# A change to a kernel

A Trainium2 kernel in Tile for eight cores. Each change is traced through the code before it is run; then its result is given, and at the end why.

## The inputs

From the reference program:

~~~python
kernel_name = 'mk_adaln_d1_jaxref_r4_f95c16'
~~~

The reference program's inputs, by name, type and shape, before any split over the cores:

~~~text
L0_attn_u: bfloat16 [1, 2048, 512]
L0_attn_in_proj_w: bfloat16 [2320, 512]
L0_attn_conv_w: bfloat16 [1280, 4]
L0_attn_conv_b: bfloat16 [1280]
L0_attn_dt_bias: bfloat16 [16]
L0_attn_A_log: bfloat16 [16]
L0_attn_D_skip: bfloat16 [16]
L0_attn_norm_w: bfloat16 [1024]
L0_attn_out_proj_w: bfloat16 [512, 1024]
L0_ffn_w_gate: bfloat16 [512, 2048]
L0_ffn_w_up: bfloat16 [512, 2048]
L0_ffn_w_down: bfloat16 [2048, 512]
L0_c: bfloat16 [1, 512]
L0_wmod: bfloat16 [512, 3072]
~~~

## The kernel

This version passes the check below. Parts that the changes do not touch are left out, as marked.

~~~python
import numpy as np
import concourse.bass as bass
import concourse.tile as tile
from concourse import mybir
from concourse.replica_groups import PhysicalAddress, get_dma_mask_from_physical, logical_to_physical_core_id
import ml_dtypes
BF = mybir.dt.bfloat16
F32 = mybir.dt.float32
AF = mybir.ActivationFunctionType
OP = mybir.AluOpType
ALL = [list(range(8))]
def input_shard_spec():
    return {}
def _consts():
    i = np.arange(128)
    ident = np.eye(128)
    neg = np.where(i[None, :] < i[:, None], -1e30, 0.0)
    q, a = i // 16, i % 16
    mk = ((a[:, None] == a[None, :]) & (q[:, None] < q[None, :])).astype(np.float64)
    id3 = np.zeros((128, 16))
    for h in range(16):
        id3[[h, 64 + h, 96 + h], h] = 1.0
    tri = (i[:, None] <= i[None, :]).astype(np.float64)
    cb = np.concatenate([ident, tri, neg, mk, id3], axis=1).astype(ml_dtypes.bfloat16)
    j8 = np.arange(8)
    aw = np.concatenate([q[None, :] < j8[:, None], j8[:, None] < j8[None, :]], axis=1).astype(np.float32)
    s3 = np.zeros((24, 8), np.float32)
    for r in range(8):
        s3[3 * r:3 * r + 3, r] = 1.0
    return cb, aw, s3
def kernel(tc, ins, outs):
    nc = tc.nc
    V, S, G, T, SP = nc.vector, nc.scalar, nc.gpsimd, nc.tensor, nc.sync
# ... lines 34 to 38 left out
    cb_d = nc.inline_tensor(cbn, "const_bf")
# ... lines 40 to 44 left out
    with es:
        cp = es.enter_context(tc.tile_pool(name="cp", bufs=1))
        ep_es = contextlib.ExitStack()
        ep = ep_es.enter_context(tc.tile_pool(name="ep", bufs=1, side="right"))
        pp = es.enter_context(tc.tile_pool(name="pp", bufs=6, space=bass.MemoryType.PSUM))
        pa = es.enter_context(tc.tile_pool(name="pa", bufs=2, space=bass.MemoryType.PSUM))
        def ps(dt=F32, n=512):
            return pp.tile([128, n], dt, tag="b", name="psb")
        def pacc():
            return pa.tile([128, 512], F32, tag="a", name="psa")
        es.enter_context(tc.manual_schedule())
        XTa = cp.tile([128, 8, 2, 128], BF, name="XTa")
        XTb = cp.tile([128, 8, 2, 128], BF, name="XTb")
        ZT = cp.tile([128, 8, 4, 128], BF, name="ZT")
        woT = cp.tile([128, 8, 512], BF, name="woT")
        mall = cp.tile([24, 256], F32, name="mall")
        dall = cp.tile([8, 16], F32, name="dall")
        Sx = cp.tile([128, 1024], BF, name="Sx")
        Pin = cp.tile([128, 1024], BF, name="Pin")
        every = cp.tile([128, 2, 8, 512], BF, name="every")
# ... lines 65 to 67 left out
        sem_i = [0]
        def bcast(dst, src, **pat):
            sem = cc.sems[sem_i[0]]
            sem_i[0] += 1
            inc = cc.remote_dma_broadcast_einops(dst, src, remote_sem=sem, **pat)
            cc.wait_inc(sem, inc, acquire=[dst])
        ccol = cp.tile([128, 4], BF, name="ccol")
        wm = cp.tile([128, 4, 256], BF, name="wm")
        cb = cp.tile([128, 528], BF, name="cb")
        ident, neg, mk, id3 = cb[:, 0:128], cb[:, 256:384], cb[:, 384:512], cb[:, 512:528]
        cwr = cp.tile([10, 512], BF, name="cwr")
        hv = cp.tile([128, 3, 16], BF, name="hv")
        wn = cp.tile([128, 4, 512], BF, name="wn")
        wnd = cp.tile([16, 512], BF, name="wnd")
        xm = cp.tile([128, 2, 512], BF, name="xm")
        xh = cp.tile([128, 512], BF, name="xh")
        nz = cp.tile([128, 1], F32, name="nz")
        s3 = cp.tile([24, 8], F32, name="s3")
        aw = cp.tile([8, 136], F32, name="aw")
        cbr = cp.tile([1, 1280], BF, name="cbr")
        nw = cp.tile([128, 1], BF, name="nw")
        won = cp.tile([128, 4, 128], BF, name="won")
        wg = cp.tile([128, 4, 2048], BF, name="wg")
        wu = cp.tile([128, 4, 2048], BF, name="wu")
        wd = cp.tile([128, 16, 512], BF, name="wd")
        wma = wd[:, 0:8, :].rearrange("p (k x) d -> p k (x d)", k=4)
        wmod = ins["L0_wmod"]
        S.preload_act_table_set("natural_log_exp_and_others")
        S.dma_start(ccol[:], ins["L0_c"][0, :].rearrange("(k p) -> p k", p=128))
        SP.dma_start(cb[:, 0:128], cb_d[:, 0:128])
        G.dma_start(cwr[:], ins["L0_attn_conv_w"][:, :].rearrange("(t p) k -> t (p k)", p=128))
        G.dma_start(hv[:, 0, :], ins["L0_attn_dt_bias"][:].partition_broadcast(128))
        G.dma_start(hv[:, 1, :], ins["L0_attn_A_log"][:].partition_broadcast(128))
        G.dma_start(cb[:, 128:528], cb_d[:, 128:528])
        G.dma_start(hv[:, 2, :], ins["L0_attn_D_skip"][:].partition_broadcast(128))
        G.dma_start(s3[:], s3_d[:, :])
        pid = SP.partition_id()
        V.memset(xh[:], 0.0)
        def load_wma(E, k):
            E.dma_start(wma[:, k, :], wmod[k * 128:(k + 1) * 128, 0:1024])
# ... lines 108 to 123 left out
        M0 = ep.tile([128, 16, 256], BF, name="M0")
        wup = M0[:, 0:2, :].rearrange("p h l -> p (h l)")
        V.memset(wup, 0.0)
        epsc = cp.tile([128, 1], F32, name="epsc")
        V.memset(epsc[:], 1e-5)
        ones_bf = cp.tile([128, 128], BF, name="ones_bf")
        V.memset(ones_bf[:], 1.0)
        dA3 = cp.tile([128, 2, 128], F32, name="dA3")
        V.memset(dA3[:], 0.0)
        cf = ep.tile([128, 256], F32, name="cf")
        V.memset(cf[:, 128:256], 1.0)
        TRI, TRI1, ONES = cf[:, 0:256], cf[:, 0:128], cf[:, 128:256]
        def warm(n):
            pw = pacc()
            for _ in range(n):
                T.matmul(pw[:], wup[:, 0:128], wup, start=True, stop=True)
        diag = ep.tile([128, 40, 128], BF, name="diag")
        cwf = cp.tile([128, 10, 4], F32, name="cwf")
        def mk_diag(i0, i1, eng=0):
            for i in range(i0, i1):
                w = cwf[:, i // 4, i % 4:i % 4 + 1]
                if eng != 1:
                    (V, S, G)[eng].tensor_scalar(diag[:, i, :], ident, w, None, OP.mult)
                else:
                    S.activation(diag[:, i, :], ident, AF.Copy, scale=w)
        ce = cp.tile([128, 4], F32, name="ce")
        S.activation(ce[:], ccol[:], AF.Exp, scale=-1.0)
        V.tensor_scalar(ce[:], ce[:], 1.0, None, OP.add)
        V.reciprocal(ce[:], ce[:])
        scf = cp.tile([128, 4], F32, name="scf")
        sc = cp.tile([128, 4, 3], BF, name="sc")
# ... lines 155 to 159 left out
        V.tensor_copy(sc[:, :, 2], scf[:])
        def w_transpose(src, m, dst, eng):
            p = ps(BF, 1024)
            for k in range(4):
                T.transpose(p[:, k * 128:k * 128 + m], src[:, k * 128:(k + 1) * 128], ident[0:m, 0:m])
            v = p[:, 0:512].rearrange("p (k m) -> p k m", k=4)[:, :, 0:m]
            if eng == 0:
                V.tensor_copy(dst, v)
            else:
                S.copy(dst, v)
        xTm = cp.tile([128, 4, 128], BF, name="xTm")
        zTm = cp.tile([128, 4, 128], BF, name="zTm")
        wTl = cp.tile([128, 4, 272], BF, name="wTl")
        def rsqrt(dst, src, scale=1.0):
            S.activation(dst, src, AF.Ln, bias=epsc[:, 0:1], scale=scale)
            S.activation(dst, dst, AF.Exp, scale=-0.5)
        xs = [xm[:, 0, :], xm[:, 1, :], xh[:]]
        mv = cp.tile([128, 3, 2], F32, name="l1mv")
        rs1 = cp.tile([128, 3], F32, name="l1rs")
        st = cp.tile([128, 3, 6], F32, name="l1st")
        xns = [cp.tile([128, 512], BF, name="xn%d" % i) for i in range(3)]
        mods = cp.tile([128, 24], F32, name="mods")
        modh = cp.tile([128, 8], F32, name="modh")
        sa, ca, ga = mods[:, 0:4], mods[:, 4:8], mods[:, 8:12]
        sb_, cb_, gb = mods[:, 12:16], mods[:, 16:20], mods[:, 20:24]
        warm(8)
        pcw = ps(BF, 1024)
        for k in range(4):
            T.transpose(pcw[:, k * 10:k * 10 + 10], cwr[:, k:512:4], ident[0:10, 0:10])
        V.tensor_copy(cwf[:].rearrange("p t k -> p k t"), pcw[:, 0:40].rearrange("p (k t) -> p k t", k=4))
        mk_diag(0, 4, 1)
        w_transpose(wn[:, 0, :], 128, xTm[:], 1)
        bcast(XTa[:], xTm[:, 0:2, :], repeat="R p k c -> S p R k c")
        bcast(XTb[:], xTm[:, 2:4, :], repeat="R p k c -> S p R k c")
        mk_diag(4, 10, 2)
        pmod = ps()
# ... lines 196 to 223 left out
        hT = ep.tile([128, 4, 260], BF, name="hT")
# ... lines 225 to 234 left out
        negA = cp.tile([128, 16], F32, name="negA")
        S.activation(negA[:], hv[:, 1, :], AF.Exp)
        pd = ps()
        for tt in range(2):
# ... lines 239 to 241 left out
        dtr = cp.tile([128, 2, 16], F32, name="dtr")
        dt = cp.tile([128, 2, 16], F32, name="dt")
        tmp = cp.tile([128, 2, 16], F32, name="tmpdt")
# ... lines 245 to 251 left out
        xbc = ep.tile([128, 10, 260], BF, name="xbc")
        def proj_xbc(t, eng):
            p = ps()
            for k in range(4):
                if t >= 8:
                    w = wTl[:, k, (t - 8) * 128:(t - 7) * 128]
                else:
                    w = (XTa, XTb)[k // 2][:, t, k % 2, :]
                T.matmul(p[:, 0:259], w, hT[:, k, 1:260], start=(k == 0), stop=(k == 3))
            if eng == 0:
                V.tensor_copy(xbc[:, t, 1:260], p[:, 0:259])
            else:
                S.copy(xbc[:, t, 1:260], p[:, 0:259])
        proj_xbc(8, 1)
        proj_xbc(9, 1)
        V.tensor_copy(TRI1, cb[:, 128:256])
        V.scalar_tensor_tensor(dt[:], dtr[:], 0.0, tmp[:], OP.max, OP.add)
        dA = cp.tile([128, 3, 16], F32, name="dA")
        V.scalar_tensor_tensor(dA[:, 0:2], dt[:], -1.0, negA[:].unsqueeze(1).to_broadcast([128, 2, 16]), OP.mult, OP.mult)
        V.tensor_tensor(dA[:, 2], dA[:, 0], dA[:, 1], OP.add)
        for o in (0, 64, 96):
            V.tensor_copy(dA3[:, :, o:o + 16], dA[:, 0:2])
        pde = ps()
        T.matmul(pde[:, 0:32], TRI1, dA[:, 0:2].rearrange("p t h -> p (t h)"), start=True, stop=True)
        T.matmul(pde[:, 16:48].rearrange("p (t h) -> p t h", t=2), ONES, dA[:, 0:3:2], start=False, stop=True, skip_group_check=True)
        pcs = ps()
        T.matmul(pcs[:, 0:256], dA3[:, 0, :], TRI, start=True, stop=True)
        T.matmul(pcs[:, 128:256], dA3[:, 1, :], TRI1, start=False, stop=True, skip_group_check=True)
        dtot = cp.tile([1, 16], F32, name="dtot")
        V.tensor_copy(dtot[:], pde[0:1, 32:48])
        bcast(dall[:], dtot[:], repeat="R p f -> S (R p) f")
        mrow = cp.tile([3, 256], F32, name="mrow")
        pm_ = ps()
        for k in range(4):
            T.matmul(pm_[0:3, 0:256], sc[:, k, :], wm[:, k, :], start=(k == 0), stop=(k == 3))
        S.copy(mrow[:], pm_[0:3, 0:256])
        bcast(mall[:], mrow[:], repeat="R p f -> S (R p) f")
        G.memset(wg[0:1, 0, 0:1], 0.0)
        SP.dma_start(wg[:], ins["L0_ffn_w_gate"][:, :].rearrange("(k p) i -> p k i", p=128))
        G.memset(wu[0:1, 0, 0:1], 0.0)
        SP.dma_start(wu[:], ins["L0_ffn_w_up"][:, :].rearrange("(k p) i -> p k i", p=128))
        proj_xbc(0, 1)
        proj_xbc(1, 1)
        cs3 = cp.tile([128, 256], BF, name="cs3")
        r1 = cp.tile([128, 256], F32, name="r1")
        V.tensor_copy(cs3[:], pcs[:, 0:256])
        V.tensor_tensor(r1[:], pcs[:, 0:256], cs3[:], OP.subtract)
        V.tensor_copy(cs3[64:128, :], r1[64:128, :])
        V.tensor_tensor(cs3[96:128, :], r1[96:128, :], cs3[96:128, :], OP.subtract)
        cst = cp.tile([128, 3, 16], F32, name="cst")
        V.tensor_copy(cst[:], pde[:, 0:48].rearrange("p (t h) -> p t h", t=3))
        dec = cp.tile([128, 2, 16], F32, name="dec")
        V.tensor_tensor(dec[:], cst[:, 2:3].to_broadcast([128, 2, 16]), cst[:, 0:2], OP.subtract)
        lnd = cp.tile([128, 2, 16], F32, name="lnd")
# ... lines 306 to 308 left out
        wdec = cp.tile([128, 2, 16], BF, name="wdec")
        V.tensor_tensor(wdec[:], dt[:], dec[:], OP.mult)
        V.tensor_tensor(lnd[:], lnd[:], cst[:, 0:2], OP.subtract)
        ecs = cp.tile([16, 256], BF, name="ecs")
        S.activation(ecs[:], pcs[0:16, 0:256], AF.Exp)
        cbf = cp.tile([128, 2], F32, name="cbf")
        def conv_cm(t, v):
            for k in range(4):
                T.matmul(v, diag[:, t * 4 + k, :], xbc[:, t, 1 + k:257 + k], start=(k == 0 and t == 8), stop=True, skip_group_check=True)
        def conv_tm(ts, tt, p):
            n = len(ts) * 128
            T.matmul(p[:, 0:n], ones_bf[0:1, :], cbr[:, ts[0] * 128:ts[0] * 128 + n], start=True, stop=True)
            for i, t in enumerate(ts):
                for k in range(4):
                    o = 1 + k + tt * 128
                    T.matmul(p[:, i * 128:(i + 1) * 128], xbc[:, t, o:o + 128], diag[:, t * 4 + k, :],
                             start=False, stop=True, skip_group_check=True)
        BT = cp.tile([128, 256], BF, name="BT")
        CT = cp.tile([128, 256], BF, name="CT")
        Bt = cp.tile([128, 2, 128], BF, name="Bt")
        X = ep.tile([128, 2, 1024], BF, name="X")
        Xw = ep.tile([128, 2, 1024], BF, name="Xw")
        XD = ep.tile([128, 2, 1024], BF, name="XD")
        def bc(a, n=64, h=16):
            return a.unsqueeze(2).to_broadcast([128, h, n])
        M1 = ep.tile([128, 16, 128], BF, name="M1")
        CBs = cp.tile([128, 384], BF, name="CBs")
        sz = ep.tile([128, 8, 256], BF, name="sz")
        sel2 = cp.tile([16, 8, 128], BF, name="sel2")
        def sel(h):
            return id3[:, h:h + 1].to_broadcast([128, 128])
        def seg0(i):
            p = ps()
            p3 = p[:].rearrange("p (h l) -> p h l", h=2)
            for j in range(2):
                T.matmul(p3[:, j, :], sel(2 * i + j), cs3[:], start=(j == 0), stop=True, skip_group_check=True)
            T.matmul(p3[:, :, 0:128], ident, neg.unsqueeze(1).to_broadcast([128, 2, 128]), start=False, stop=True, skip_group_check=True)
            for j in range(2):
                h = 2 * i + j
                S.activation(M0[:, h, :], p3[:, j, :], AF.Exp, bias=lnd[:, 0, h:h + 1])
        def mcb(b):
            hh = slice(4 * b, 4 * b + 4)
            V.tensor_tensor(M0[:, hh], M0[:, hh], CBs[:, 0:256].unsqueeze(1).to_broadcast([128, 4, 256]), OP.mult)
            V.tensor_tensor(M1[:, hh], M1[:, hh], CBs[:, 256:384].unsqueeze(1).to_broadcast([128, 4, 128]), OP.mult)
        def seg1(i):
            p = ps()
            p3 = p[:].rearrange("p (h l) -> p h l", h=4)
            for j in range(4):
                T.matmul(p3[:, j, :], sel(4 * i + j), cs3[:, 128:256], start=(j == 0), stop=True, skip_group_check=True)
            T.matmul(p3, ident, neg.unsqueeze(1).to_broadcast([128, 4, 128]), start=False, stop=True, skip_group_check=True)
            for j in range(4):
                h = 4 * i + j
                S.activation(M1[:, h, :], p3[:, j, :], AF.Exp, bias=lnd[:, 1, h:h + 1])
        Ay = cp.tile([128, 8, 256], BF, name="Ay")
        Gz = cp.tile([128, 8, 256], BF, name="Gz")
        def ydiag(b):
            p = ps()
            p3 = p[:].rearrange("p (c l) -> p c l", c=2)
            for c in range(2):
                t = 2 * b + c
                for tt in range(2):
                    T.matmul(p3[:, c, tt * 128:(tt + 1) * 128], XD[:, tt, t * 128:(t + 1) * 128], ident,
                             start=(c == 0 and tt == 0), stop=True, skip_group_check=True)
            for c in range(2):
                for e in range(2):
                    h = 4 * b + 2 * c + e
                    T.matmul(p3[e * 64:e * 64 + 64, c, :], X[:, 0, h * 64:h * 64 + 64], M0[:, h, :],
                             start=False, stop=True, skip_group_check=True)
                    T.matmul(p3[e * 64:e * 64 + 64, c, 128:256], X[:, 1, h * 64:h * 64 + 64], M1[:, h, :],
                             start=False, stop=True, skip_group_check=True)
            V.tensor_tensor(Ay[:, 2 * b:2 * b + 2, :], p3, sz[:, 2 * b:2 * b + 2, :], OP.mult)
        def gz(b):
            p = ps()
            p3 = p[:].rearrange("p (c l) -> p c l", c=2)
            for c in range(2):
                t = 2 * b + c
                T.matmul(p3[:, c, :], sel2[:, t, :], ecs[:], start=True, stop=True)
            gv = Gz[:, 2 * b:2 * b + 2, :]
            S.copy(gv, p3)
            V.tensor_tensor(gv, gv, sz[:, 2 * b:2 * b + 2, :], OP.mult)
        def x_mm(half, tt, p):
            conv_tm(list(range(half * 4, half * 4 + 4)), tt, p)
            return p
        def x_out(half, tt, p):
            xs_ = X[:, tt, half * 512:(half + 1) * 512]
            S.activation(xs_, p[:], AF.Silu)
            hs_ = slice(half * 8, half * 8 + 8)
            x3 = xs_.rearrange("p (h c) -> p h c", c=64)
            sl = slice(half * 512, (half + 1) * 512)
            V.tensor_tensor(Xw[:, tt, sl].rearrange("p (h c) -> p h c", c=64), x3, bc(wdec[:, tt, hs_], h=8), OP.mult)
            G.tensor_tensor(XD[:, tt, sl].rearrange("p (h c) -> p h c", c=64), x3, bc(hv[:, 2, hs_], h=8), OP.mult)
        def clip_gate(x, shape, nm):
            m = cp.tile(shape, F32, name=nm)
            V.scalar_tensor_tensor(m[:], x, -1.0, x, OP.mult, OP.max)
            V.tensor_scalar(m[:], m[:], 0.25, None, OP.max)
            s = cp.tile(shape, F32, name=nm + "s")
            V.tensor_scalar(s[:], x, 0.0, 2.0, OP.is_ge, OP.mult)
            V.scalar_tensor_tensor(m[:], s[:], -1.0, m[:], OP.add, OP.mult)
            return m
        mk_diag(32, 40, 2)
        proj_xbc(2, 0)
        proj_xbc(3, 0)
        proj_xbc(4, 0)
        seg1(0)
        proj_xbc(5, 0)
        seg1(1)
        mk_diag(10, 15)
        proj_xbc(6, 0)
        p = ps()
        p3 = p[:, 0:16].rearrange("p (r i) -> p r i", i=2)
        for i in range(2):
            T.matmul(p3[:, :, i], mall[:, i * 128:(i + 1) * 128], s3[:], start=True, stop=True)
        V.tensor_copy(mods[:, 8:24], p[:, 0:16])
        dm = cp.tile([8, 8, 16], F32, name="dm")
        V.tensor_tensor(dm[:], dall[:].unsqueeze(1).to_broadcast([8, 8, 16]),
                        aw[:, 128:136].unsqueeze(2).to_broadcast([8, 8, 16]), OP.mult)
        seg1(2)
        mk_diag(15, 20)
        proj_xbc(7, 0)
        pl = ps()
        T.matmul(pl[:, 0:128], aw[:, 0:128], dm[:].rearrange("j r h -> j (r h)"), start=True, stop=True)
        seg1(3)
        coef = cp.tile([128, 8, 16], BF, name="coef")
        S.activation(coef[:], pl[:, 0:128].rearrange("p (r h) -> p r h", r=8), AF.Exp)
        Wp = ep.tile([128, 16, 8, 16], BF, name="Wp")
        G.tensor_tensor(Wp[:], coef[:].rearrange("p r h -> p h r").unsqueeze(3).to_broadcast([128, 16, 8, 16]),
                        mk.rearrange("p (r a) -> p r a", r=8).unsqueeze(1).to_broadcast([128, 16, 8, 16]), OP.mult)
        mk_diag(20, 28)
        x00 = x_mm(0, 0, pacc())
        seg0(0)
        seg0(1)
        x01 = x_mm(0, 1, pacc())
        gac = clip_gate(ga, [128, 4], "gac")
        for t in range(4):
            V.tensor_scalar(won[:, t, :], won[:, t, :], gac[:, t:t + 1], None, OP.mult)
        nwf = cp.tile([128, 1], F32, name="nwf")
        V.tensor_copy(nwf[:], nw[:])
        seg0(2)
        seg0(3)
        wom = cp.tile([128, 512], BF, name="wom")
        p = ps(BF, 1024)
        for t in range(4):
            T.transpose(p[:, t * 128:(t + 1) * 128], won[:, t, :], ident)
        V.tensor_scalar(wom[:], p[:, 0:512], nwf[:, 0:1], None, OP.mult)
        bcast(woT[:], wom[:], repeat="R p f -> S p R f")
        p = ps()
        for i in range(2):
            T.matmul(p[:, i:i + 1], cbr[0:1, 1024 + i * 128:1152 + i * 128], ones_bf[0:1, 0:1], start=True, stop=True)
        V.tensor_copy(cbf[:], p[:, 0:2])
        seg0(4)
        seg0(5)
        V.tensor_scalar(cb_, cb_, 1.0, None, OP.add)
        gbc = clip_gate(gb, [128, 4], "gbc")
        gbB = cp.tile([128, 4, 128], BF, name="gbB")
        V.tensor_copy(gbB[:], gbc[:].unsqueeze(2).to_broadcast([128, 4, 128]))
        V.tensor_copy(sel2[:].rearrange("p t (a b) -> p (t a) b", a=2), ident[0:16, 0:16].unsqueeze(2).to_broadcast([16, 16, 64]))
        p = ps()
        for k in range(4):
            T.matmul(p[:, k * 128:(k + 1) * 128], gbB[:, k, :], ident, start=True, stop=True)
        gbr = cp.tile([128, 512], F32, name="gbr")
        V.tensor_copy(gbr[:], p[:])
        mk_diag(28, 32)
        seg0(6)
        seg0(7)
        S.preload_act_table_set("silu_and_others")
        pb = ps()
        conv_cm(8, pb[:, 0:256])
        conv_cm(9, pb[:, 256:512])
        x10 = x_mm(1, 0, ps())
        S.activation(BT[:], pb[:, 0:256], AF.Silu, bias=cbf[:, 0:1])
        S.activation(CT[:], pb[:, 256:512], AF.Silu, bias=cbf[:, 1:2])
        x_out(0, 0, x00)
        x_out(0, 1, x01)
        pt = ps(BF, 1024)
        for tt in range(2):
            T.transpose(pt[:, tt * 128:(tt + 1) * 128], BT[:, tt * 128:(tt + 1) * 128], ident)
        V.tensor_copy(Bt[:].rearrange("p t c -> p (t c)"), pt[:, 0:256])
        p = ps()
        T.matmul(p[:, 0:256], BT[:, 0:128], CT[:], start=True, stop=True)
        T.matmul(p[:, 256:384], BT[:, 128:256], CT[:, 128:256], start=True, stop=True)
        x11 = x_mm(1, 1, ps())
        V.tensor_copy(CBs[:], p[:, 0:384])
        x_out(1, 0, x10)
        x_out(1, 1, x11)
        mcb(0)
        Ssb = cp.tile([128, 1024], BF, name="Ssb")
        def zproj(b):
            p = ps()
            for t in (2 * b, 2 * b + 1):
                for k in range(4):
                    T.matmul(p[:, (t % 2) * 256:(t % 2) * 256 + 256], ZT[:, t, k, :], hT[:, k, 4:260], start=(k == 0), stop=(k == 3))
            S.activation(sz[:, 2 * b:2 * b + 2, :], p[:].rearrange("p (c l) -> p c l", c=2), AF.Silu)
        def state(half):
            p = ps()
            for tt in range(2):
                T.matmul(p[:], Bt[:, tt, :], Xw[:, tt, half * 512:(half + 1) * 512], start=(tt == 0), stop=(tt == 1))
            S.copy(Ssb[:, half * 512:(half + 1) * 512], p[:])
        state(0)
        zproj(0)
        state(1)
        bcast(Sx[:], Ssb[:], rearrange="R (S a) f -> S (R a) f")
        Pb = Ssb
        def prefix(half, eng):
            p = ps()
            for j in range(8):
                h = half * 8 + j
                T.matmul(p[:, j * 64:(j + 1) * 64], Wp[:, h, :, :].rearrange("p r a -> p (r a)"),
                         Sx[:, h * 64:(h + 1) * 64], start=True, stop=True, skip_group_check=True)
            o = Pb[:, half * 512:(half + 1) * 512]
            if eng == 0:
                V.tensor_copy(o, p[:])
            else:
                S.copy(o, p[:])
        mcb(1)
        zproj(1)
        gz(0)
        zproj(2)
        ydiag(0)
        mcb(2)
        zproj(3)
        prefix(0, 1)
        gz(1)
        prefix(1, 1)
        bcast(Pin[:], Pb[:], rearrange="R (S a) f -> S (R a) f")
        G.memset(wd[0:1, 0, 0:1], 0.0)
        SP.dma_start(wd[:].rearrange("p (g j) d -> p g j d", j=4),
                     ins["L0_ffn_w_down"][:, :].rearrange("(g p j) d -> p g j d", p=128, j=4))
        S.preload_act_table_set("natural_log_exp_and_others")
        ydiag(1)
        mcb(3)
        gz(2)
        ydiag(2)
        gz(3)
        ydiag(3)
        for i in range(16):
            G.tensor_tensor(wd[:, i, :], wd[:, i, :], gbr[:], OP.mult)
        y = cp.tile([128, 8, 256], BF, name="y")
        y2 = sz
        rms = cp.tile([128, 2], F32, name="rms")
        x2 = cp.tile([128, 2, 512], F32, name="x2")
        hT2 = cp.tile([128, 4, 256], BF, name="hT2")
        mv2 = cp.tile([128, 2, 2], F32, name="l2mv")
        rs2 = cp.tile([128, 2], F32, name="l2rs")
        st2 = cp.tile([128, 2, 6], F32, name="l2st")
        po = [None, None]
        def y_tile(tt):
            tk = slice(tt * 128, (tt + 1) * 128)
            for b in range(2):
                p = ps()
                p3 = p[:].rearrange("p (c l) -> p c l", c=4)
                for c in range(4):
                    t = 4 * b + c
                    T.matmul(p3[:, c, :], Pin[:, t * 128:(t + 1) * 128], CT[:, tk], start=True, stop=True)
                yb = y[:, 4 * b:4 * b + 4, tk]
                V.tensor_tensor(yb, p3, Gz[:, 4 * b:4 * b + 4, tk], OP.mult)
                V.tensor_tensor(yb, yb, Ay[:, 4 * b:4 * b + 4, tk], OP.add)
        pm = [None, None]
        def sq_tile(tt):
            tk = slice(tt * 128, (tt + 1) * 128)
            pm[tt] = ps()
            for b in range(2):
                S.activation(y2[:, 4 * b:4 * b + 4, tk], y[:, 4 * b:4 * b + 4, tk], AF.Square)
        def o_tile(tt):
            tk = slice(tt * 128, (tt + 1) * 128)
            po[tt] = ps()
            def om(ts):
                for t in ts:
                    T.matmul(po[tt][:], y[:, t, tk], woT[:, t, :], start=(t == 0), stop=(t == 7))
            om(range(6))
            for t in range(8):
                T.matmul(pm[tt][:, 0:1], y2[:, t, tk], ones_bf[:, 0:1], start=(t == 0), stop=(t == 7))
            om(range(6, 8))
            rsqrt(rms[:, tt:tt + 1], pm[tt][:, 0:1], scale=1.0 / 1024)
        def x2_stt(tt):
            V.scalar_tensor_tensor(x2[:, tt, :], po[tt][:], rms[:, tt:tt + 1], xm[:, tt, :], OP.mult, OP.add)
        def x2_stat(tt):
            V.bn_stats(st2[:, tt, :], x2[:, tt, :])
            V.bn_aggr(mv2[:, tt, :], st2[:, tt, :])
            rsqrt(rs2[:, tt:tt + 1], mv2[:, tt, 1:2])
        def x2_norm(tt):
            V.tensor_scalar(xns[tt][:], x2[:, tt, :], mv2[:, tt, 0:1], rs2[:, tt:tt + 1], OP.subtract, OP.mult)
        def h2_tile(tt):
            p = ps(BF, 1024)
            for k in range(4):
                T.transpose(p[:, k * 128:(k + 1) * 128], xns[tt][:, k * 128:(k + 1) * 128], ident)
            for k in range(4):
                d = hT2[:, k, tt * 128:(tt + 1) * 128]
                if k < 2 or tt:
                    V.tensor_scalar(d, p[:, k * 128:(k + 1) * 128], cb_[:, k:k + 1], sb_[:, k:k + 1], OP.mult, OP.add)
                else:
                    S.activation(d, p[:, k * 128:(k + 1) * 128], AF.Identity, bias=sb_[:, k:k + 1], scale=cb_[:, k:k + 1])
# ... lines 600 to 615 left out
        wk = es.enter_context(tc.tile_pool(name="wk", bufs=3, side="right", reuse_waits="tile"))
        lp = es.enter_context(tc.tile_pool(name="lp", bufs=1, side="right", reuse_waits="tile"))
        hs = lp.tile([128, 2, 16, 128], BF, name="hs")
        fin = lp.tile([128, 2, 512], BF, name="fin")
        fo = lp.tile([128, 2, 512], F32, name="fo")
        def gu_mm(tt, g):
            tk = slice(tt * 128, (tt + 1) * 128)
            r = []
            for w in (wg, wu):
                p = ps()
                for j in range(4):
                    c0 = g * 512 + j
                    for k in range(4):
                        T.matmul(p[:, j * 128:(j + 1) * 128], w[:, k, c0:c0 + 509:4], hT2[:, k, tk],
                                 start=(k == 0), stop=(k == 3))
                r.append(p[:].rearrange("p (j l) -> p j l", j=4))
            return r
        unit = {}
        def front(tt, g, pgu):
            u_ = unit[tt, g] = tuple(wk.tile([128, 4, 128], BF, name=n) for n in ("h", "sg", "ub"))
            S.activation(u_[1][:], pgu[0], AF.Silu)
            S.copy(u_[2][:], pgu[1])
        def mid(tt, g):
            h, sg, ub = unit[tt, g]
            V.tensor_tensor(h[:], ub[:], sg[:], OP.mult)
            S.activation(sg[:], h[:], AF.Abs)
        cmp_ = {}
        def back1(tt, g):
            a = unit[tt, g][1]
            c1 = wk.tile([128, 3, 128], BF, name="c1")
            c2 = wk.tile([128, 2, 128], BF, name="c2")
            c3 = wk.tile([128, 128], BF, name="c3")
            w = wk.tile([128, 4, 128], BF, name="w")
            V.tensor_tensor(c1[:], a[:, 0:3], a[:, 1:4], OP.is_ge)
            V.tensor_tensor(c2[:], a[:, 0:2], a[:, 2:4], OP.is_ge)
            V.tensor_tensor(c3[:], a[:, 0], a[:, 3], OP.is_ge)
            cmp_[tt, g] = c1, c2, c3, w
        def sums(tt, g, E):
            c1, c2, c3, w = cmp_[tt, g]
            E.tensor_tensor(w[:, 0:2], c1[:, 0:2], c2[:], OP.add)
            E.tensor_tensor(w[:, 2:4], c1[:, 1:3], c2[:], OP.add)
        def back2(tt, g):
            h = unit[tt, g][0]
            c1, c2, c3, w = cmp_[tt, g]
            V.tensor_tensor(w[:, 0:4:3], w[:, 0:4:3], c3[:].unsqueeze(1).to_broadcast([128, 2, 128]), OP.add)
            V.tensor_tensor(w[:, 1:3], w[:, 1:3], c1[:, 0:3:2], OP.subtract)
            for j, (op, thr) in enumerate([(OP.is_ge, 2.0), (OP.is_ge, 1.0), (OP.is_le, 0.0), (OP.is_le, 1.0)]):
                V.scalar_tensor_tensor(hs[:, tt, g * 4 + j], w[:, j], thr, h[:, j], op, OP.mult)
        def down(tt, gs, acc, c=slice(0, 512)):
            for g in gs:
                for j in range(4):
                    i = g * 4 + j
                    T.matmul(acc[:, c], hs[:, tt, i, :], wd[:, i, c], start=(i == 0), stop=(i == 15), skip_group_check=True)
        def finish(tt, acc, c=slice(0, 512)):
            V.tensor_tensor(fin[:, tt, c], acc[:, c], x2[:, tt, c], OP.add)
# ... lines 671 to 723 left out
~~~

## The check

Each version is built for the chip and then run in the instruction-level simulator with its race detector on. The run must end, and the outputs must be finite and agree with the reference within bounds. A version can fail by a data race, a semaphore race, a deadlock, NaN or inf, wrong values, a read of memory that it has not written, or a refusal by the build. The simulator fills memory that was never written with NaN and refuses most reads of bytes that still belong to an earlier tile. Tile gives a tile its slot at its first write; tiles of one tag take their slots in the order in which the code first writes them, while other ready work may be reordered; a deadlock over slots is found when the kernel is built.

## Change 1, to the kernel above

~~~diff
--- before.py
+++ after.py
@@ -14,14 +14,13 @@
 def _consts():
     i = np.arange(128)
     ident = np.eye(128)
-    neg = np.where(i[None, :] < i[:, None], -1e30, 0.0)
     q, a = i // 16, i % 16
     mk = ((a[:, None] == a[None, :]) & (q[:, None] < q[None, :])).astype(np.float64)
     id3 = np.zeros((128, 16))
     for h in range(16):
         id3[[h, 64 + h, 96 + h], h] = 1.0
     tri = (i[:, None] <= i[None, :]).astype(np.float64)
-    cb = np.concatenate([ident, tri, neg, mk, id3], axis=1).astype(ml_dtypes.bfloat16)
+    cb = np.concatenate([ident, tri, mk, id3], axis=1).astype(ml_dtypes.bfloat16)
     j8 = np.arange(8)
     aw = np.concatenate([q[None, :] < j8[:, None], j8[:, None] < j8[None, :]], axis=1).astype(np.float32)
     s3 = np.zeros((24, 8), np.float32)
@@ -73,8 +72,8 @@
             cc.wait_inc(sem, inc, acquire=[dst])
         ccol = cp.tile([128, 4], BF, name="ccol")
         wm = cp.tile([128, 4, 256], BF, name="wm")
-        cb = cp.tile([128, 528], BF, name="cb")
-        ident, neg, mk, id3 = cb[:, 0:128], cb[:, 256:384], cb[:, 384:512], cb[:, 512:528]
+        cb = cp.tile([128, 400], BF, name="cb")
+        ident, mk, id3 = cb[:, 0:128], cb[:, 256:384], cb[:, 384:400]
         cwr = cp.tile([10, 512], BF, name="cwr")
         hv = cp.tile([128, 3, 16], BF, name="hv")
         wn = cp.tile([128, 4, 512], BF, name="wn")
@@ -98,7 +97,7 @@
         G.dma_start(cwr[:], ins["L0_attn_conv_w"][:, :].rearrange("(t p) k -> t (p k)", p=128))
         G.dma_start(hv[:, 0, :], ins["L0_attn_dt_bias"][:].partition_broadcast(128))
         G.dma_start(hv[:, 1, :], ins["L0_attn_A_log"][:].partition_broadcast(128))
-        G.dma_start(cb[:, 128:528], cb_d[:, 128:528])
+        G.dma_start(cb[:, 128:400], cb_d[:, 128:400])
         G.dma_start(hv[:, 2, :], ins["L0_attn_D_skip"][:].partition_broadcast(128))
         G.dma_start(s3[:], s3_d[:, :])
         pid = SP.partition_id()
@@ -137,15 +136,17 @@
             pw = pacc()
             for _ in range(n):
                 T.matmul(pw[:], wup[:, 0:128], wup, start=True, stop=True)
-        diag = ep.tile([128, 40, 128], BF, name="diag")
+        diag = ep.tile([128, 24, 128], BF, name="diag")
+        diagD = ep.tile([128, 16, 128], BF, name="diagD")
         cwf = cp.tile([128, 10, 4], F32, name="cwf")
-        def mk_diag(i0, i1, eng=0):
-            for i in range(i0, i1):
-                w = cwf[:, i // 4, i % 4:i % 4 + 1]
-                if eng != 1:
-                    (V, S, G)[eng].tensor_scalar(diag[:, i, :], ident, w, None, OP.mult)
-                else:
-                    S.activation(diag[:, i, :], ident, AF.Copy, scale=w)
+        def tri_select(dst, src, n, op):
+            G.affine_select(out=dst, in_=src, pattern=[[0, n], [1, 128]], compare_op=op, fill=0.0, base=0, channel_multiplier=-1)
+        def mk_diag(t0, t1, i0):
+            n = 4 * (t1 - t0)
+            tri_select(diag[:, i0:i0 + n, :],
+                       cwf[:, t0:t1, :].rearrange("p t k -> p (t k)").unsqueeze(2).to_broadcast([128, n, 128]), n, OP.is_equal)
+        def keep_causal(m, n):
+            tri_select(m, m, n, OP.is_ge)
         ce = cp.tile([128, 4], F32, name="ce")
         S.activation(ce[:], ccol[:], AF.Exp, scale=-1.0)
         V.tensor_scalar(ce[:], ce[:], 1.0, None, OP.add)
@@ -187,11 +188,11 @@
         for k in range(4):
             T.transpose(pcw[:, k * 10:k * 10 + 10], cwr[:, k:512:4], ident[0:10, 0:10])
         V.tensor_copy(cwf[:].rearrange("p t k -> p k t"), pcw[:, 0:40].rearrange("p (k t) -> p k t", k=4))
-        mk_diag(0, 4, 1)
         w_transpose(wn[:, 0, :], 128, xTm[:], 1)
         bcast(XTa[:], xTm[:, 0:2, :], repeat="R p k c -> S p R k c")
         bcast(XTb[:], xTm[:, 2:4, :], repeat="R p k c -> S p R k c")
-        mk_diag(4, 10, 2)
+        mk_diag(8, 10, 16)
+        mk_diag(0, 4, 0)
         pmod = ps()
         pm3 = pmod[:, 0:24].rearrange("p (j i) -> p j i", i=3)
         for k in range(4):
@@ -288,10 +289,16 @@
         bcast(mall[:], mrow[:], repeat="R p f -> S (R p) f")
         G.memset(wg[0:1, 0, 0:1], 0.0)
         SP.dma_start(wg[:], ins["L0_ffn_w_gate"][:, :].rearrange("(k p) i -> p k i", p=128))
-        G.memset(wu[0:1, 0, 0:1], 0.0)
-        SP.dma_start(wu[:], ins["L0_ffn_w_up"][:, :].rearrange("(k p) i -> p k i", p=128))
-        proj_xbc(0, 1)
-        proj_xbc(1, 1)
+        tri_select(diagD[:], hv[:, 2, :].unsqueeze(2).to_broadcast([128, 16, 128]), 16, OP.is_equal)
+        proj_xbc(4, 1)
+        proj_xbc(5, 1)
+        proj_xbc(6, 1)
+        proj_xbc(7, 1)
+        cbf = cp.tile([128, 6], F32, name="cbf")
+        p = ps()
+        for i in range(6):
+            T.matmul(p[:, i:i + 1], cbr[0:1, 512 + i * 128:640 + i * 128], ones_bf[0:1, 0:1], start=True, stop=True)
+        V.tensor_copy(cbf[:], p[:, 0:6])
         cs3 = cp.tile([128, 256], BF, name="cs3")
         r1 = cp.tile([128, 256], F32, name="r1")
         V.tensor_copy(cs3[:], pcs[:, 0:256])
@@ -311,24 +318,37 @@
         V.tensor_tensor(lnd[:], lnd[:], cst[:, 0:2], OP.subtract)
         ecs = cp.tile([16, 256], BF, name="ecs")
         S.activation(ecs[:], pcs[0:16, 0:256], AF.Exp)
-        cbf = cp.tile([128, 2], F32, name="cbf")
+        xc = ep.tile([128, 4, 256], BF, name="xc")
+        xca = ep.tile([128, 2, 256], F32, name="xca")
+        def conv_dve(ts):
+            for k in range(4):
+                for j, t in enumerate(ts):
+                    src, w, acc_ = xbc[:, t, 1 + k:257 + k], cwf[:, t, k:k + 1], xca[:, j, :]
+                    if k == 0:
+                        V.tensor_scalar(acc_, src, w, cbf[:, t - 4:t - 3], OP.mult, OP.add)
+                    else:
+                        V.scalar_tensor_tensor(xc[:, t - 4, :] if k == 3 else acc_, src, w, acc_, OP.mult, OP.add)
         def conv_cm(t, v):
             for k in range(4):
-                T.matmul(v, diag[:, t * 4 + k, :], xbc[:, t, 1 + k:257 + k], start=(k == 0 and t == 8), stop=True, skip_group_check=True)
-        def conv_tm(ts, tt, p):
-            n = len(ts) * 128
-            T.matmul(p[:, 0:n], ones_bf[0:1, :], cbr[:, ts[0] * 128:ts[0] * 128 + n], start=True, stop=True)
-            for i, t in enumerate(ts):
+                T.matmul(v, diag[:, t * 4 - 16 + k, :], xbc[:, t, 1 + k:257 + k], start=(k == 0 and t == 8), stop=True, skip_group_check=True)
+        def x_mm(half, tt, p):
+            if half:
+                for i in range(4):
+                    T.matmul(p[:, i * 128:(i + 1) * 128], xc[:, i, tt * 128:(tt + 1) * 128], ident,
+                             start=(i == 0), stop=True, skip_group_check=True)
+                return p
+            T.matmul(p[:], ones_bf[0:1, :], cbr[:, 0:512], start=True, stop=True)
+            for t in range(4):
                 for k in range(4):
                     o = 1 + k + tt * 128
-                    T.matmul(p[:, i * 128:(i + 1) * 128], xbc[:, t, o:o + 128], diag[:, t * 4 + k, :],
+                    T.matmul(p[:, t * 128:(t + 1) * 128], xbc[:, t, o:o + 128], diag[:, t * 4 + k, :],
                              start=False, stop=True, skip_group_check=True)
+            return p
         BT = cp.tile([128, 256], BF, name="BT")
         CT = cp.tile([128, 256], BF, name="CT")
         Bt = cp.tile([128, 2, 128], BF, name="Bt")
         X = ep.tile([128, 2, 1024], BF, name="X")
         Xw = ep.tile([128, 2, 1024], BF, name="Xw")
-        XD = ep.tile([128, 2, 1024], BF, name="XD")
         def bc(a, n=64, h=16):
             return a.unsqueeze(2).to_broadcast([128, h, n])
         M1 = ep.tile([128, 16, 128], BF, name="M1")
@@ -342,10 +362,10 @@
             p3 = p[:].rearrange("p (h l) -> p h l", h=2)
             for j in range(2):
                 T.matmul(p3[:, j, :], sel(2 * i + j), cs3[:], start=(j == 0), stop=True, skip_group_check=True)
-            T.matmul(p3[:, :, 0:128], ident, neg.unsqueeze(1).to_broadcast([128, 2, 128]), start=False, stop=True, skip_group_check=True)
             for j in range(2):
                 h = 2 * i + j
                 S.activation(M0[:, h, :], p3[:, j, :], AF.Exp, bias=lnd[:, 0, h:h + 1])
+            keep_causal(M0[:, 2 * i:2 * i + 2, 0:128], 2)
         def mcb(b):
             hh = slice(4 * b, 4 * b + 4)
             V.tensor_tensor(M0[:, hh], M0[:, hh], CBs[:, 0:256].unsqueeze(1).to_broadcast([128, 4, 256]), OP.mult)
@@ -355,27 +375,23 @@
             p3 = p[:].rearrange("p (h l) -> p h l", h=4)
             for j in range(4):
                 T.matmul(p3[:, j, :], sel(4 * i + j), cs3[:, 128:256], start=(j == 0), stop=True, skip_group_check=True)
-            T.matmul(p3, ident, neg.unsqueeze(1).to_broadcast([128, 4, 128]), start=False, stop=True, skip_group_check=True)
             for j in range(4):
                 h = 4 * i + j
                 S.activation(M1[:, h, :], p3[:, j, :], AF.Exp, bias=lnd[:, 1, h:h + 1])
+            keep_causal(M1[:, 4 * i:4 * i + 4, :], 4)
         Ay = cp.tile([128, 8, 256], BF, name="Ay")
         Gz = cp.tile([128, 8, 256], BF, name="Gz")
         def ydiag(b):
             p = ps()
             p3 = p[:].rearrange("p (c l) -> p c l", c=2)
             for c in range(2):
-                t = 2 * b + c
-                for tt in range(2):
-                    T.matmul(p3[:, c, tt * 128:(tt + 1) * 128], XD[:, tt, t * 128:(t + 1) * 128], ident,
-                             start=(c == 0 and tt == 0), stop=True, skip_group_check=True)
-            for c in range(2):
                 for e in range(2):
                     h = 4 * b + 2 * c + e
-                    T.matmul(p3[e * 64:e * 64 + 64, c, :], X[:, 0, h * 64:h * 64 + 64], M0[:, h, :],
-                             start=False, stop=True, skip_group_check=True)
-                    T.matmul(p3[e * 64:e * 64 + 64, c, 128:256], X[:, 1, h * 64:h * 64 + 64], M1[:, h, :],
-                             start=False, stop=True, skip_group_check=True)
+                    o = p3[e * 64:e * 64 + 64, c, :]
+                    x0, x1 = (X[:, tt, h * 64:h * 64 + 64] for tt in range(2))
+                    for d, x, m in ((o, x0, M0[:, h, :]), (o[:, 128:256], x1, M1[:, h, :]),
+                                    (o[:, 0:128], x0, diagD[:, h, :]), (o[:, 128:256], x1, diagD[:, h, :])):
+                        T.matmul(d, x, m, start=(c == 0 and d is o), stop=True, skip_group_check=True)
             V.tensor_tensor(Ay[:, 2 * b:2 * b + 2, :], p3, sz[:, 2 * b:2 * b + 2, :], OP.mult)
         def gz(b):
             p = ps()
@@ -384,11 +400,7 @@
                 t = 2 * b + c
                 T.matmul(p3[:, c, :], sel2[:, t, :], ecs[:], start=True, stop=True)
             gv = Gz[:, 2 * b:2 * b + 2, :]
-            S.copy(gv, p3)
-            V.tensor_tensor(gv, gv, sz[:, 2 * b:2 * b + 2, :], OP.mult)
-        def x_mm(half, tt, p):
-            conv_tm(list(range(half * 4, half * 4 + 4)), tt, p)
-            return p
+            V.tensor_tensor(gv, p3, sz[:, 2 * b:2 * b + 2, :], OP.mult)
         def x_out(half, tt, p):
             xs_ = X[:, tt, half * 512:(half + 1) * 512]
             S.activation(xs_, p[:], AF.Silu)
@@ -396,7 +408,6 @@
             x3 = xs_.rearrange("p (h c) -> p h c", c=64)
             sl = slice(half * 512, (half + 1) * 512)
             V.tensor_tensor(Xw[:, tt, sl].rearrange("p (h c) -> p h c", c=64), x3, bc(wdec[:, tt, hs_], h=8), OP.mult)
-            G.tensor_tensor(XD[:, tt, sl].rearrange("p (h c) -> p h c", c=64), x3, bc(hv[:, 2, hs_], h=8), OP.mult)
         def clip_gate(x, shape, nm):
             m = cp.tile(shape, F32, name=nm)
             V.scalar_tensor_tensor(m[:], x, -1.0, x, OP.mult, OP.max)
@@ -405,15 +416,10 @@
             V.tensor_scalar(s[:], x, 0.0, 2.0, OP.is_ge, OP.mult)
             V.scalar_tensor_tensor(m[:], s[:], -1.0, m[:], OP.add, OP.mult)
             return m
-        mk_diag(32, 40, 2)
-        proj_xbc(2, 0)
-        proj_xbc(3, 0)
-        proj_xbc(4, 0)
         seg1(0)
-        proj_xbc(5, 0)
+        conv_dve((4, 5))
+        proj_xbc(0, 1)
         seg1(1)
-        mk_diag(10, 15)
-        proj_xbc(6, 0)
         p = ps()
         p3 = p[:, 0:16].rearrange("p (r i) -> p r i", i=2)
         for i in range(2):
@@ -422,91 +428,67 @@
         dm = cp.tile([8, 8, 16], F32, name="dm")
         V.tensor_tensor(dm[:], dall[:].unsqueeze(1).to_broadcast([8, 8, 16]),
                         aw[:, 128:136].unsqueeze(2).to_broadcast([8, 8, 16]), OP.mult)
+        proj_xbc(1, 0)
         seg1(2)
-        mk_diag(15, 20)
-        proj_xbc(7, 0)
+        proj_xbc(2, 0)
         pl = ps()
         T.matmul(pl[:, 0:128], aw[:, 0:128], dm[:].rearrange("j r h -> j (r h)"), start=True, stop=True)
-        seg1(3)
         coef = cp.tile([128, 8, 16], BF, name="coef")
         S.activation(coef[:], pl[:, 0:128].rearrange("p (r h) -> p r h", r=8), AF.Exp)
+        seg1(3)
+        S.preload_act_table_set("silu_and_others")
+        proj_xbc(3, 0)
+        conv_dve((6, 7))
         Wp = ep.tile([128, 16, 8, 16], BF, name="Wp")
         G.tensor_tensor(Wp[:], coef[:].rearrange("p r h -> p h r").unsqueeze(3).to_broadcast([128, 16, 8, 16]),
                         mk.rearrange("p (r a) -> p r a", r=8).unsqueeze(1).to_broadcast([128, 16, 8, 16]), OP.mult)
-        mk_diag(20, 28)
+        pb = ps()
+        conv_cm(8, pb[:, 0:256])
+        conv_cm(9, pb[:, 256:512])
+        S.activation(BT[:], pb[:, 0:256], AF.Silu, bias=cbf[:, 4:5])
+        S.activation(CT[:], pb[:, 256:512], AF.Silu, bias=cbf[:, 5:6])
         x00 = x_mm(0, 0, pacc())
-        seg0(0)
-        seg0(1)
+        x_out(0, 0, x00)
         x01 = x_mm(0, 1, pacc())
+        x_out(0, 1, x01)
+        pt = ps(BF, 1024)
+        for tt in range(2):
+            T.transpose(pt[:, tt * 128:(tt + 1) * 128], BT[:, tt * 128:(tt + 1) * 128], ident)
+        V.tensor_copy(Bt[:].rearrange("p t c -> p (t c)"), pt[:, 0:256])
+        x10 = x_mm(1, 0, ps())
+        x_out(1, 0, x10)
+        x11 = x_mm(1, 1, ps())
+        x_out(1, 1, x11)
         gac = clip_gate(ga, [128, 4], "gac")
         for t in range(4):
             V.tensor_scalar(won[:, t, :], won[:, t, :], gac[:, t:t + 1], None, OP.mult)
         nwf = cp.tile([128, 1], F32, name="nwf")
         V.tensor_copy(nwf[:], nw[:])
-        seg0(2)
-        seg0(3)
-        wom = cp.tile([128, 512], BF, name="wom")
-        p = ps(BF, 1024)
-        for t in range(4):
-            T.transpose(p[:, t * 128:(t + 1) * 128], won[:, t, :], ident)
-        V.tensor_scalar(wom[:], p[:, 0:512], nwf[:, 0:1], None, OP.mult)
-        bcast(woT[:], wom[:], repeat="R p f -> S p R f")
-        p = ps()
-        for i in range(2):
-            T.matmul(p[:, i:i + 1], cbr[0:1, 1024 + i * 128:1152 + i * 128], ones_bf[0:1, 0:1], start=True, stop=True)
-        V.tensor_copy(cbf[:], p[:, 0:2])
-        seg0(4)
-        seg0(5)
-        V.tensor_scalar(cb_, cb_, 1.0, None, OP.add)
-        gbc = clip_gate(gb, [128, 4], "gbc")
-        gbB = cp.tile([128, 4, 128], BF, name="gbB")
-        V.tensor_copy(gbB[:], gbc[:].unsqueeze(2).to_broadcast([128, 4, 128]))
-        V.tensor_copy(sel2[:].rearrange("p t (a b) -> p (t a) b", a=2), ident[0:16, 0:16].unsqueeze(2).to_broadcast([16, 16, 64]))
-        p = ps()
-        for k in range(4):
-            T.matmul(p[:, k * 128:(k + 1) * 128], gbB[:, k, :], ident, start=True, stop=True)
-        gbr = cp.tile([128, 512], F32, name="gbr")
-        V.tensor_copy(gbr[:], p[:])
-        mk_diag(28, 32)
-        seg0(6)
-        seg0(7)
-        S.preload_act_table_set("silu_and_others")
-        pb = ps()
-        conv_cm(8, pb[:, 0:256])
-        conv_cm(9, pb[:, 256:512])
-        x10 = x_mm(1, 0, ps())
-        S.activation(BT[:], pb[:, 0:256], AF.Silu, bias=cbf[:, 0:1])
-        S.activation(CT[:], pb[:, 256:512], AF.Silu, bias=cbf[:, 1:2])
-        x_out(0, 0, x00)
-        x_out(0, 1, x01)
-        pt = ps(BF, 1024)
-        for tt in range(2):
-            T.transpose(pt[:, tt * 128:(tt + 1) * 128], BT[:, tt * 128:(tt + 1) * 128], ident)
-        V.tensor_copy(Bt[:].rearrange("p t c -> p (t c)"), pt[:, 0:256])
-        p = ps()
-        T.matmul(p[:, 0:256], BT[:, 0:128], CT[:], start=True, stop=True)
-        T.matmul(p[:, 256:384], BT[:, 128:256], CT[:, 128:256], start=True, stop=True)
-        x11 = x_mm(1, 1, ps())
-        V.tensor_copy(CBs[:], p[:, 0:384])
-        x_out(1, 0, x10)
-        x_out(1, 1, x11)
-        mcb(0)
         Ssb = cp.tile([128, 1024], BF, name="Ssb")
+        pz = [None] * 4
         def zproj(b):
-            p = ps()
+            pz[b] = p = ps()
             for t in (2 * b, 2 * b + 1):
                 for k in range(4):
                     T.matmul(p[:, (t % 2) * 256:(t % 2) * 256 + 256], ZT[:, t, k, :], hT[:, k, 4:260], start=(k == 0), stop=(k == 3))
-            S.activation(sz[:, 2 * b:2 * b + 2, :], p[:].rearrange("p (c l) -> p c l", c=2), AF.Silu)
+        def zsilu(b):
+            S.activation(sz[:, 2 * b:2 * b + 2, :], pz[b][:].rearrange("p (c l) -> p c l", c=2), AF.Silu)
         def state(half):
             p = ps()
             for tt in range(2):
                 T.matmul(p[:], Bt[:, tt, :], Xw[:, tt, half * 512:(half + 1) * 512], start=(tt == 0), stop=(tt == 1))
             S.copy(Ssb[:, half * 512:(half + 1) * 512], p[:])
+        zproj(0)
+        p = ps()
+        T.matmul(p[:, 0:256], BT[:, 0:128], CT[:], start=True, stop=True)
+        T.matmul(p[:, 256:384], BT[:, 128:256], CT[:, 128:256], start=True, stop=True)
+        V.tensor_copy(CBs[:], p[:, 0:384])
         state(0)
-        zproj(0)
+        zproj(1)
+        zsilu(0)
         state(1)
         bcast(Sx[:], Ssb[:], rearrange="R (S a) f -> S (R a) f")
+        zsilu(1)
         Pb = Ssb
         def prefix(half, eng):
             p = ps()
@@ -519,26 +501,54 @@
                 V.tensor_copy(o, p[:])
             else:
                 S.copy(o, p[:])
-        mcb(1)
-        zproj(1)
+        V.tensor_copy(sel2[:].rearrange("p t (a b) -> p (t a) b", a=2), ident[0:16, 0:16].unsqueeze(2).to_broadcast([16, 16, 64]))
+        zproj(2)
+        zsilu(2)
         gz(0)
-        zproj(2)
-        ydiag(0)
-        mcb(2)
         zproj(3)
-        prefix(0, 1)
+        zsilu(3)
+        S.preload_act_table_set("natural_log_exp_and_others")
+        wom = cp.tile([128, 512], BF, name="wom")
+        p = ps(BF, 1024)
+        for t in range(4):
+            T.transpose(p[:, t * 128:(t + 1) * 128], won[:, t, :], ident)
+        V.tensor_scalar(wom[:], p[:, 0:512], nwf[:, 0:1], None, OP.mult)
+        seg0(0)
         gz(1)
-        prefix(1, 1)
+        seg0(1)
+        prefix(0, 0)
+        prefix(1, 0)
         bcast(Pin[:], Pb[:], rearrange="R (S a) f -> S (R a) f")
+        bcast(woT[:], wom[:], repeat="R p f -> S p R f")
         G.memset(wd[0:1, 0, 0:1], 0.0)
         SP.dma_start(wd[:].rearrange("p (g j) d -> p g j d", j=4),
                      ins["L0_ffn_w_down"][:, :].rearrange("(g p j) d -> p g j d", p=128, j=4))
-        S.preload_act_table_set("natural_log_exp_and_others")
+        G.memset(wu[0:1, 0, 0:1], 0.0)
+        SP.dma_start(wu[:], ins["L0_ffn_w_up"][:, :].rearrange("(k p) i -> p k i", p=128))
+        seg0(2)
+        seg0(3)
+        mcb(0)
+        seg0(4)
+        gz(2)
+        ydiag(0)
+        seg0(5)
+        mcb(1)
+        seg0(6)
+        gz(3)
         ydiag(1)
+        seg0(7)
+        mcb(2)
+        ydiag(2)
+        V.tensor_scalar(cb_, cb_, 1.0, None, OP.add)
+        gbc = clip_gate(gb, [128, 4], "gbc")
+        gbB = cp.tile([128, 4, 128], BF, name="gbB")
+        V.tensor_copy(gbB[:], gbc[:].unsqueeze(2).to_broadcast([128, 4, 128]))
         mcb(3)
-        gz(2)
-        ydiag(2)
-        gz(3)
+        p = ps()
+        for k in range(4):
+            T.matmul(p[:, k * 128:(k + 1) * 128], gbB[:, k, :], ident, start=True, stop=True)
+        gbr = cp.tile([128, 512], F32, name="gbr")
+        S.copy(gbr[:], p[:])
         ydiag(3)
         for i in range(16):
             G.tensor_tensor(wd[:, i, :], wd[:, i, :], gbr[:], OP.mult)
~~~

### Trace

1. The diff, in order.
 - `_consts`: `neg` is dropped and `cb` goes from 528 to 400 columns. The slices and the DMA follow.
 - `diag` goes from 40 to 24 blocks and `diagD` (16) is new. `mk_diag` becomes a GpSimd `affine_select`, and `keep_causal` is added.
 - Early `mk_diag` calls are (8,10,16) and (0,4,0).
 - The `wu` load moves later, `diagD` is built, tiles 4 to 7 are projected first, and `cbf` becomes six columns.
 - `conv_dve`, `xc` and `xca` are new. `x_mm` has two branches. `XD` goes.
 - `seg0`/`seg1` lose the mask matmul. `ydiag` uses `diagD`. `gz` reads PSUM on Vector.
 - The middle is reordered: `seg0`, `woT`, `gbr`, `sel2` and the table preloads all move. `zproj` splits off `zsilu`.

2. Constants: 128+128+128+16 = 400. `ident` is 0:128, tri 128:256, `mk` 256:384 and `id3` 384:400. `V.tensor_copy(TRI1, cb[:, 128:256])` still gets tri. The printed code has no remaining read of `neg`.

3. Do the diagonals carry the right weights? In the pattern `[[0, n], [1, 128]]` with multiplier -1 the tested value is column minus partition, and `is_equal` keeps the diagonal. `mk_diag(8, 10, 16)` fills 16..23 and `mk_diag(0, 4, 0)` fills 0..15. `conv_cm(8)` reads `t * 4 - 16 + k` = 16..19, and t=9 reads 20..23. `x_mm(0)` reads 0..15. Every block read has been written. Source and destination are SBUF, so GpSimd touches no PSUM.

4. Space: `XD` gives back 2·1024·2 = 4096 bytes a partition. `xc` takes 4·256·2 = 2048 and `xca` 2·256·4 = 2048. `diag` plus `diagD` equals the old `diag`. `ep` is level; `cp` loses 256 bytes in `cb` and `cbf` gains 16.

5. The Vector convolution: `cbf` column i holds channels 512+128i, the last being 1152:1280, the end of `cbr`. For t=4, column 0 is used; for t=7, column 3. BT and CT use columns 4 and 5. The k=0 trip writes `xca`, k=1 and 2 update it, and k=3 writes `xc[:, t - 4]`; the source runs to 257+3 = 260, the width of `xbc`. The second call overwrites `xca` only after the first has read it, and Tile orders that. `x_mm(1)` multiplies `xc` by `ident`: the first matmul has start and clears the bank's bits, so the other three overwrite their columns, as the Trainium skill's PSUM page states.

6. `ydiag`: with c=0, e=0 the first matmul has `d is o`, so start clears quadrants 0 and 1 of the bank; e=1 does quadrants 2 and 3. With c=1 start is false and columns 256:512 have clear bits, so the 256-wide M0 product overwrites. M1 and the two `diagD` products then add. The D term is x0 into 0:128 and x1 into 128:256, what `XD` times `ident` gave. The sliced tuples are new objects, so they get no start.

7. Does removing the mask spoil M0? Below the diagonal the exponent is cs[l] - cs[s] + ln dt, where cs[l] - cs[s] is positive since cs falls. Across 127 steps it could pass the fp32 limit and give inf before `keep_causal`. The select with `is_ge` replaces those entries by 0.0 rather than multiplying, and `mcb` reads M0 only afterwards. For `seg0` the mask covers 0:128, and 128:256 is wholly causal. M1 is 128 wide and all masked. No inf reaches a matmul; whether one occurs on the way depends on the drawn A_log and dt, which are not printed.

8. PSUM slots, tag "b", six of them. The order is `pde`, `pcs`, `pm_`, proj 4, 5, 6, 7, then the `cbf` tile. `pde` is last read by the `cst` copy and `pcs` by `ecs`, both after the `cbf` copy on Vector. Would the seventh tile wait for `pde`? With strict rotation, proj 7 would need `pde`, whose reader on Vector sits behind the `cbf` copy, which needs a matmul behind proj 7: a cycle. With slots taken from a free pool, `pm_` is released by `S.copy(mrow...)` and proj 4 by its own Scalar copy, both earlier in the code. Proj 7 takes the former and the `cbf` tile the latter; `pde` and `pcs` stay held. Tile's slot allocation is from released slots, so the cycle does not form, though this is the tightest place.

9. Later slots: `pz[0]`, CB, state 0, `pz[1]`, then `zsilu(0)`, state 1, `zsilu(1)`, `pz[2]`. At most four are held. Tag "a", two slots: in code order `x00` is drained before `x01` is written.

10. Tables: `silu_and_others` is loaded after the last `seg1` Exp and the `coef` Exp. BT, CT, `x_out` and all four `zsilu` lie between it and the `natural_log_exp` preload; `seg0` lies after. The copies fit either.

11. Order of the remaining data. `sel2` is written before `gz(0)`. `zsilu(b)` precedes `gz(b)` and `ydiag(b)`; `mcb(b)` follows `seg0(2b)` and `seg0(2b+1)`. `gbr` is written before the `wd` scaling. `cb_` gets its 1.0 before `h2_tile`. `gv = p3 * sz` has one PSUM input, which Vector may take.

12. Broadcasts: `woT` now follows Pin, so each takes a different `cc.sems` index, but one program gives all eight cores the same numbering. `woT` has its own buffer. `Pb` reuses `Ssb`; the writer moves from Scalar to Vector, and the send's read of `Ssb` is a tracked access that the copy waits for. The body of `cc` is left out. The `wu` load has no printed reader before `gu_mm`.

13. Weighing: indices, diagonals, accumulation flags and table sets close. Two doubts remain: the eight-tile stretch of step 8, closed by `S.copy(mrow[:], ...)` and the projection copies freeing slots early, and the overflow of step 7, closed by `keep_causal`. The riskiest new access is the first write of proj 7 into a reused bank. The forecast is a pass, with a slot deadlock as the likeliest failure.

Verdict before the run: it passes the check (chance of passing: 62 in 100).

### Result

The version produced NaN or inf.

~~~text
concourse.bass_interp.WorkerFailure: Worker process crashed during simulation: 1 (exit code 1), 2 (exit code 1), 3 (exit code 1), 4 (exit code 1), 5 (exit code 1), 6 (exit code 1), 7 (exit code 1), 8 (exit code 1)
Worker 1 raised bass_rust.NonfiniteError: dt.float32@psb_531_set+384:[[512, 128], [1, 128]]_acted has 2602 nonfinite elements, 15.88134765625%
(The other workers' errors are in this exception's `raised`, and on stderr.)
~~~

## Trying a fix

Step 7 found this. psb_531_set+384, 128 columns wide, fits p3[:, 3, :] in seg1; the checker stops at the Exp output with 2602 nonfinite elements, before keep_causal. The exponent must be bounded before Exp; seg0 has the same slip in columns 0:128.

~~~diff
--- before.py
+++ after.py
@@ -363,4 +363,5 @@
             for j in range(2):
                 T.matmul(p3[:, j, :], sel(2 * i + j), cs3[:], start=(j == 0), stop=True, skip_group_check=True)
+            V.tensor_tensor(p3[:, :, 0:128], p3[:, :, 0:128], bc(cst[:, 0, 2 * i:2 * i + 2], 128, 2), OP.min)
             for j in range(2):
                 h = 2 * i + j
@@ -376,4 +377,5 @@
             for j in range(4):
                 T.matmul(p3[:, j, :], sel(4 * i + j), cs3[:, 128:256], start=(j == 0), stop=True, skip_group_check=True)
+            V.tensor_tensor(p3, p3, bc(cst[:, 1, 4 * i:4 * i + 4], 128, 4), OP.min)
             for j in range(4):
                 h = 4 * i + j
~~~

The minimum of cs[l] and cs[s] leaves causal entries unchanged up to rounding and holds every other exponent at ln dt, so Exp stays finite and keep_causal still zeroes those entries. Each new operation has one PSUM input and a four-byte output, and takes no space. Each bank now also waits for Vector, but only for work earlier in the code. The remaining risk is a later fault that this one hid. Chance of passing: 77 in 100.

The patched version passed the check.

The run confirms that the two `OP.min` lines in `seg0` and `seg1` cure the fault: Exp gets a bounded exponent and no inf arises, and no second fault showed. The mask matmul and `neg` stay out. Given up is the direct step from matmul to Exp, since Scalar now waits for Vector in each call. No run tested the `seg0` hunk alone, and the patched version was not run on a chip.

## Why change 1 failed

The rule that decides is the check's: NaN or inf fails a version, and the simulator tests the activation's own result, before any later select. Until the change, the matmul with `neg` added -1e30 below the diagonal in PSUM, so Exp gave 0 there.

The objection is the checker's. By the code, an inf here would reach no result on a chip either: `keep_causal` writes `fill=0.0` over these entries before `mcb` or `ydiag` reads them.

The trace in hindsight. Step 7 found the right place and closed it wrongly, and step 13 repeated the closing. Step 7 ended with "No inf reaches a matmul; whether one occurs on the way depends on the drawn A_log and dt". It took replacing the inf afterwards to be enough, while the check's list of failures does not confine NaN or inf to the outputs.

An average step of 1 over 127 positions gives 127, which passes the fp32 Exp limit of about 88.7 for any ln dt above about -38, so no extreme input is needed. The -1e30 that the change removed was a sign that these exponents had been suppressed before Exp, not after.

Step 8's slot stretch was ranked as the likeliest failure. The build succeeded, so no such cycle formed, and the patched version passes with the order of those tiles unchanged. The counts in steps 2, 4 and 5 hold.

To carry over. When a causal mask moves from before an Exp to after it, bound the exponent of the masked entries wherever it can overflow: the simulator rejects an inf in the activation's own result, even if a later select overwrites it.
